# A change to a kernel

A Trainium2 kernel in Tile. Each change is traced through the code before it is run; then its result is given, and at the end why.

## The reference

~~~python
import numpy as np
import jax
import jax.numpy as jnp
def _softmax(x, axis=-1):
    return jax.nn.softmax(x, axis=axis)
def _gelu(x):
    return jax.nn.gelu(x, approximate=True)
def _silu(x):
    return jax.nn.silu(x)
def _sigmoid(x):
    return jax.nn.sigmoid(x)
def _layernorm(x, axis=-1, eps=1e-05):
    m = jnp.mean(x, axis=axis, keepdims=True)
    v = jnp.var(x, axis=axis, keepdims=True)
    return (x - m) / jnp.sqrt(v + eps)
def _scatter_add(tgt, idx, src, axis=0):
    return tgt.at[idx].add(src)
def _segment_sum(src, seg, n):
    return jax.ops.segment_sum(src, seg, n)
kernel_name = 'mk_prb_d1_jaxref_r4_6e888b'
def setup_inputs(seed: int=0):
    np.random.seed(seed)
    _w = jnp.asarray
    def _L0_attn_setup():
        import jax, jax.numpy as jnp
        import numpy as np
        D_MODEL = 256
        N_HEADS = 16
        HEAD_DIM = D_MODEL // N_HEADS
        BATCH = 2
        SEQ = 512
        def _alibi_bias(seq_len, n_heads, dtype):
            slopes = 1.0 / 2.0 ** (jnp.arange(n_heads, dtype=dtype) / n_heads)
            rel = jnp.arange(seq_len, dtype=dtype)[None, :] - jnp.arange(seq_len, dtype=dtype)[:, None]
            return slopes[:, None, None] * rel[None, :, :]
        key = jax.random.key(seed)
        ks = jax.random.split(key, 9)
        s = 0.02
        return {'x': jax.random.normal(ks[0], (BATCH, SEQ, D_MODEL), dtype=jnp.float32), 'Wq': jax.random.normal(ks[1], (D_MODEL, D_MODEL), dtype=jnp.float32) * s, 'bq': jnp.zeros((D_MODEL,), dtype=jnp.float32), 'Wk': jax.random.normal(ks[2], (D_MODEL, D_MODEL), dtype=jnp.float32) * s, 'bk': jnp.zeros((D_MODEL,), dtype=jnp.float32), 'Wv': jax.random.normal(ks[3], (D_MODEL, D_MODEL), dtype=jnp.float32) * s, 'bv': jnp.zeros((D_MODEL,), dtype=jnp.float32), 'Wo': jax.random.normal(ks[4], (D_MODEL, D_MODEL), dtype=jnp.float32) * s, 'bo': jnpp_zeros() if False else jnp.zeros((D_MODEL,), dtype=jnp.float32)}
    _L0_attn_in = _L0_attn_setup()
    def _L0_ffn_setup():
        import jax, jax.numpy as jnp
        import numpy as np
        B, T, C = (4, 512, 256)
        E = 8
        K = 2
        H = 352
        HS = 352 * 2
        key = jax.random.key(seed)
        k = jax.random.split(key, 8)
        s = 0.02
        return {'x': jax.random.normal(k[0], (B, T, C), jnp.float32), 'Wg': jax.random.normal(k[1], (C, E), jnp.float32) * s, 'W1': jax.random.normal(k[2], (E, C, H), jnp.float32) * s, 'W2': jax.random.normal(k[3], (E, C, H), jnp.float32) * s, 'W3': jax.random.normal(k[4], (E, H, C), jnp.float32) * s, 'Ws1': jax.random.normal(k[5], (C, HS), jnp.float32) * s, 'Ws2': jax.random.normal(k[6], (C, HS), jnp.float32) * s, 'Ws3': jax.random.normal(k[7], (HS, C), jnp.float32) * s}
    _L0_ffn_in = _L0_ffn_setup()
    _d = {'L0_attn_x': _L0_attn_in['x'], 'L0_attn_Wq': _L0_attn_in['Wq'], 'L0_attn_bq': _L0_attn_in['bq'], 'L0_attn_Wk': _L0_attn_in['Wk'], 'L0_attn_bk': _L0_attn_in['bk'], 'L0_attn_Wv': _L0_attn_in['Wv'], 'L0_attn_bv': _L0_attn_in['bv'], 'L0_attn_Wo': _L0_attn_in['Wo'], 'L0_attn_bo': _L0_attn_in['bo'], 'L0_ffn_Wg': _L0_ffn_in['Wg'], 'L0_ffn_W1': _L0_ffn_in['W1'], 'L0_ffn_W2': _L0_ffn_in['W2'], 'L0_ffn_W3': _L0_ffn_in['W3'], 'L0_ffn_Ws1': _L0_ffn_in['Ws1'], 'L0_ffn_Ws2': _L0_ffn_in['Ws2'], 'L0_ffn_Ws3': _L0_ffn_in['Ws3']}
    _x0 = _d['L0_attn_x']
    _d['L0_attn_x'] = jax.random.normal(jax.random.fold_in(jax.random.key(seed), 1), (8, 1024, 256), dtype=_x0.dtype)
    del _x0
    return _d
def reference(L0_attn_x, L0_attn_Wq, L0_attn_bq, L0_attn_Wk, L0_attn_bk, L0_attn_Wv, L0_attn_bv, L0_attn_Wo, L0_attn_bo, L0_ffn_Wg, L0_ffn_W1, L0_ffn_W2, L0_ffn_W3, L0_ffn_Ws1, L0_ffn_Ws2, L0_ffn_Ws3):
    def _L0_attn_ref(x, Wq, bq, Wk, bk, Wv, bv, Wo, bo):
        import jax, jax.numpy as jnp
        import numpy as np
        D_MODEL = 256
        N_HEADS = 16
        HEAD_DIM = D_MODEL // N_HEADS
        BATCH = 2
        SEQ = 512
        def _alibi_bias(seq_len, n_heads, dtype):
            slopes = 1.0 / 2.0 ** (jnp.arange(n_heads, dtype=dtype) / n_heads)
            rel = jnp.arange(seq_len, dtype=dtype)[None, :] - jnp.arange(seq_len, dtype=dtype)[:, None]
            return slopes[:, None, None] * rel[None, :, :]
        B, S, D = x.shape
        H, Hd = (N_HEADS, HEAD_DIM)
        scale = Hd ** (-0.5)
        Q = (x @ Wq + bq).reshape(B, S, H, Hd)
        K = (x @ Wk + bk).reshape(B, S, H, Hd)
        V = (x @ Wv + bv).reshape(B, S, H, Hd)
        scores = jnp.einsum('bqhd,bkhd->bhqk', Q, K) * scale
        scores = scores + _alibi_bias(S, H, x.dtype)[None]
        attn = jax.nn.softmax(scores, axis=-1)
        out = jnp.einsum('bhqk,bkhd->bqhd', attn, V).reshape(B, S, D)
        return out @ Wo + bo
    def _L0_ffn_ref(x, Wg, W1, W2, W3, Ws1, Ws2, Ws3):
        import jax, jax.numpy as jnp
        import numpy as np
        B, T, C = (4, 512, 256)
        E = 8
        K = 2
        H = 352
        HS = 352 * 2
        b, t, c = x.shape
        xf = x.reshape(-1, c)
        n = xf.shape[0]
        router = xf @ Wg
        top_logits, idx = jax.lax.top_k(router, K)
        probs = jax.nn.softmax(top_logits.astype(jnp.float32), axis=-1).astype(x.dtype)
        w = jnp.zeros((n, E), x.dtype).at[jnp.arange(n)[:, None], idx].add(probs)
        h = jax.nn.silu(jnp.einsum('tc,ech->eth', xf, W1)) * jnp.einsum('tc,ech->eth', xf, W2)
        y = jnp.einsum('eth,ehc,te->tc', h, W3, w)
        y = y.reshape(b, t, c)
        hs = jax.nn.silu(xf @ Ws1) * (xf @ Ws2)
        y = y + (hs @ Ws3).reshape(b, t, c)
        return y
    x = L0_attn_x
    xn = _layernorm(x, axis=-1)
    x = x + _L0_attn_ref(xn, L0_attn_Wq, L0_attn_bq, L0_attn_Wk, L0_attn_bk, L0_attn_Wv, L0_attn_bv, L0_attn_Wo, L0_attn_bo) + _L0_ffn_ref(xn, L0_ffn_Wg, L0_ffn_W1, L0_ffn_W2, L0_ffn_W3, L0_ffn_Ws1, L0_ffn_Ws2, L0_ffn_Ws3)
    return x
_drawn_inputs = setup_inputs
def setup_inputs(seed=0):
    import zlib
    import numpy as np
    out = dict(_drawn_inputs(seed))
    spreads = {'L0_attn_bq': (0.0, 2.0),
     'L0_attn_bk': (0.0, 2.0),
     'L0_attn_bv': (0.0, 0.392),
     'L0_attn_bo': (0.0, 0.1)}
    factors = {'L0_attn_Wq': 8.0,
     'L0_attn_Wk': 8.0,
     'L0_ffn_Wg': 4.662,
     'L0_ffn_W1': 4.072,
     'L0_ffn_W2': 4.033,
     'L0_ffn_W3': 4.029,
     'L0_ffn_Ws1': 3.24,
     'L0_ffn_Ws2': 3.211,
     'L0_ffn_Ws3': 3.213}
    for name, (base, spread) in spreads.items():
        noise = np.random.default_rng([zlib.crc32(name.encode()), seed]).standard_normal(out[name].shape)
        drawn = base * np.exp(spread * noise) if base else spread * noise
        out[name] = jnp.asarray(drawn.astype(out[name].dtype))
    for name, factor in factors.items():
        out[name] = (out[name] * factor).astype(out[name].dtype)
    return out
~~~

## The kernel

This version passes the check below. Parts that the changes do not touch are left out, as marked.

~~~python
import heapq
from contextlib import ExitStack, nullcontext
import concourse.bass as bass
import concourse.tile as tile
from concourse import mybir
from concourse.masks import make_identity
from concourse._compat import with_exitstack
F32 = mybir.dt.float32
F32R = mybir.dt.float32r
I32 = mybir.dt.int32
U32 = mybir.dt.uint32
AF = mybir.ActivationFunctionType
ALU = mybir.AluOpType
AX = mybir.AxisListType
PSUM = bass.MemoryType.PSUM
DRAM = bass.MemoryType.DRAM
D = 256
H = 16
HD = 16
S = 1024
E = 8
HID = 352
GRP = 256
EPS = 1e-5
BLK = ((0, 128), (128, 128), (256, 96))
W1O, W2O, W3O = 0, 2 * HID, 4 * HID
PARTS = ((0, 0), (1, 0), (0, 1))
KROWS = 50
NSLOT = 4
ET = mybir.EngineType
ORDERED = {ET.PE}
# ... lines 32 to 38 stand in the diff
MXG = 620
STG = 1000
PQ = 2
LC = 4
# ... lines 43 to 48 stand in the diff
SLOW = 1
NSI = (2,6)
PJ0 = 1
PJ1 = 2
LEAD = 3
MIX = 'nnpnns'
BUFS = {"w12": 2, "oh": 3, "ln": 2}
LNW = 3 * HID
@with_exitstack
def block_kernel(ctx: ExitStack, tc, x, Wq, bq, Wk, bk, Wv, bv, Wo, bo,
                 Wg, W1, W2, W3, Ws1, Ws2, Ws3, out):
    nc = tc.nc
    NB = x.shape[0]
    NT = NB * S
    T = NT // 128
# ... lines 64 to 66 left out
    def nc_pool_dma(out, in_):
        return nc.gpsimd.dma_start(out=f32(out), in_=f32(in_))
    def dma(out, in_):
        return nc.sync.dma_start(out=f32(out), in_=f32(in_))
    if ORDERED:
        ctx.enter_context(tc.manual_schedule(engines=ORDERED))
    const = ctx.enter_context(tc.tile_pool(name="const", bufs=1))
    sb = ctx.enter_context(tc.tile_pool(name="sb", bufs=2))
    ps = ctx.enter_context(tc.tile_pool(name="ps", bufs=2, space=PSUM))
    dr = ctx.enter_context(tc.tile_pool(name="dr", bufs=1, space=DRAM))
    def gen_bank(shape, name):
        return ps.tile(shape, F32, tag="gen", bufs=3, name=name)
    w12d = dr.tile([E + 2, 128, 2 * W3O], F32R, name="w12d")
    w3d = dr.tile([E + 2, 128, 6 * D], F32R, name="w3d")
    qkd = [dr.tile([2, D, 3, S], F32R, name=f"qkd{b}") for b in range(NB)]
    vd = [dr.tile([128, 8, H, HD + 1], F32, name=f"vd{b}") for b in range(NB)]
    base = [dr.tile([128, 8, D], F32, name=f"base{b}") for b in range(NB)]
    xhd = [dr.tile([128, 8, D], F32, name=f"xhd{b}") for b in range(NB)]
# ... lines 85 to 98 stand in the diff
        return sb.tile([128, 4 * D if tag == "ln" else LNW], F32, tag=tag,
                       bufs=2 if tag == "ln" else 1, name=name)
# ... lines 101 to 131 stand in the diff
        nc.gpsimd.memset(sl[:, h:h + 1], 1.0 / 2.0 ** (h / H))
    sl2 = slope.rearrange("o (h t) -> o h t", t=2)
    shi = sb.tile([1, H], F32R, tag="mx", bufs=2, name="shi")
# ... lines 135 to 170 stand in the diff
    gexp = const.tile([1, NG], I32, name="gexp")
    wo = const.tile([128, 2, 2, D], F32R, name="wo")
    bob = const.tile([128, D], F32, name="bob")
    def later_constants():
        wos = sb.tile([128, 2, D], F32, tag="xs", bufs=XSB, name="wos")
        for j in range(4):
            for i in range(2):
                r = 32 * j + HD * i
                dma(out=wos[r:r + HD],
# ... lines 180 to 189 stand in the diff
        p = gen_bank([128, 2, GRP], "tp")
        for c in range(2):
            for k in range(2):
                nc.tensor.transpose(p[:, c, k * 128:(k + 1) * 128],
                                    src[:, k, c * 128:(c + 1) * 128], ident)
        nc.scalar.copy(xt[:, 0], p)
        nc.vector.tensor_tensor(xt[:, 1], p, xt[:, 0].bitcast(F32), ALU.subtract)
        return xt
    def ln_half(b, q, xt):
        stats = sb.tile([128, 4, 6], F32, tag="lns", bufs=2, name="stats")
        mv = sb.tile([128, 4, 2], F32, tag="lnm", bufs=2, name="mv")
# ... lines 201 to 206 stand in the diff
        ri = r.bitcast(I32)
# ... lines 208 to 214 stand in the diff
        for k in range(4):
# ... lines 216 to 228 stand in the diff
        p = gen_bank([128, 2, GRP], "qp")
        for qk, w in enumerate((wq, wk)):
            n = 0
            for c in range(2):
                for (pa, pb) in PARTS:
                    nc.tensor.matmul(p[:, qk], w[:, pa, c, m * 128:(m + 1) * 128], xt[:, pb, c],
                                     start=n == 0, stop=n == 5)
                    n += 1
        t = sb.tile([128, 2, GRP], F32, tag="t", bufs=3, name="qf")
        nc.vector.tensor_tensor(t, p, bqk[:, m].unsqueeze(2).to_broadcast([128, 2, GRP]), ALU.add)
        st = sb.tile([128, 2, 2, GRP], F32R, tag="qs", bufs=2, name="qs")
        nc.scalar.copy(st[:, 0], t)
        lo_engine().tensor_tensor(st[:, 1], t, st[:, 0].bitcast(F32), ALU.subtract)
        ms, us = slice(m * 128, (m + 1) * 128), slice(u * GRP, (u + 1) * GRP)
        for qk in range(2):
            hi = 0 if qk == 0 else 1
            dma(out=qkd[b][qk, ms, hi:hi + 2, us],
                in_=st[:, 0, qk].unsqueeze(1).to_broadcast([128, 2, GRP]))
            dma(out=qkd[b][qk, ms, 2 if qk == 0 else 0, us], in_=st[:, 1, qk])
        yield 1310
    def project_v(b, u, xt):
# ... lines 250 to 254 left out
        for k in range(2):
            p = gen_bank([128, D + E], "vp")
            n = 0
            for c in range(2):
                for (pa, pb) in PARTS:
                    nc.tensor.matmul(p, xt[:, pa, c, k * 128:(k + 1) * 128], wv[:, pb, c],
                                     start=n == 0, stop=n == 5)
                    n += 1
            nc.vector.tensor_tensor(vs[:, k, :, 0:HD], p[:, :D].rearrange("p (h d) -> p h d", d=HD),
                                    bvb.rearrange("p (h d) -> p h d", d=HD), ALU.add)
            nc.vector.tensor_copy(logits[:, 8 * b + 2 * u + k], p[:, D:])
            if k == 1 and b > 1:
                dma(out=vd[b][:, 2 * u:2 * u + 2], in_=vs)
            yield 675
    projected = set()
    def norm(first):
        halves = [(b, q) for b in range(NB) for q in range(2)]
        nts, xhs = dict(enumerate(first)), {}
        def load(h):
# ... lines 274 to 310 stand in the diff
        t = 8 * b + 2 * g + h // 2
        i = t % NSLOT
        assert loaded[i, 0] == loaded[i, 1] == t
        return qst[i], kst[i], 64 * (h % 2)
    def load_slot(t, kdma=None, only=(0, 1)):
        if t >= 8 * NB:
            return
        b, s = divmod(t, 8)
        m, s = divmod(s, 4)
# ... lines 320 to 326 stand in the diff
                    out=dst[64 * j:64 * j + 3 * HD],
                    in_=qkd[b][qk, HD * hh:HD * hh + HD].rearrange("d r s -> (d r) s"))
                if qk == 0:
                    dma(out=dst[64 * j + 48:64 * j + 50], in_=qext[2 * hh:2 * hh + 2])
    maxed = set()
    def rowmax(b, g, qh):
        mx = sb.tile([128, 2, 4, 4], F32, tag="mx", bufs=2, name="mx")
        for s in range(2):
            for qb in range(4):
                for hf in range(2):
                    for h in (2 * s, 2 * s + 1):
                        q, k, r0 = stack(b, g, h)
                        p = ps.tile([128, 512], F32, tag="mx", bufs=2, name="mxp")
                        q0 = qh * 512 + qb * 128
                        nc.tensor.matmul(p, q[r0:r0 + KROWS, q0:q0 + 128],
                                         k[r0:r0 + KROWS, hf * 512:(hf + 1) * 512],
                                         start=True, stop=True)
                        nc.vector.tensor_reduce(mx[:, hf, h, qb:qb + 1], p, AX.X, ALU.max,
                                                negate=True)
                        yield 216
        maxed.add((b, g, qh))
        nm = sb.tile([128, 16], F32, tag="nm", bufs=2, name="nm")
        nc.vector.tensor_tensor(nm.rearrange("p (h q) -> p h q", q=4), mx[:, 0], mx[:, 1], ALU.min)
        yield 0
        p = gen_bank([16, 128], "nmt")
        nc.tensor.transpose(p, nm, ident)
        hl = sb.tile([16, 2, 128], F32R, tag="nmr", bufs=1, name="nmr")
        nc.scalar.copy(hl[:, 0], p)
        nc.vector.tensor_tensor(hl[:, 1], p, hl[:, 0].bitcast(F32), ALU.subtract)
        md = dr.tile([2, 16, 128], F32R, tag="md", bufs=2, name="md")
        dma(out=md.rearrange("r q t -> q r t"), in_=hl)
        for h in range(4):
            q, k, r0 = stack(b, g, h)
            dma(out=q[r0 + 50:r0 + 52, qh * 512:(qh + 1) * 512],
                in_=md[:, 4 * h:4 * h + 4].rearrange("r q t -> r (q t)"))
        yield 110
# ... lines 363 to 365 left out
    def scores(b, g, qh, kb, h):
        q, k, r0 = stack(b, g, h)
        p = ps.tile([128, 512], F32, tag="st", bufs=2, name="st")
# ... lines 369 to 379 left out
    def normalize(b, g, qh):
        ot = sb.tile([128, 16, 32], F32, tag="t", bufs=3, name="ot")
        nc.vector.transpose(ot.rearrange("p k t -> p (k t)"), o)
        rc = sb.tile([128, 16], F32, tag="rc16", bufs=2, name="rcp")
# ... lines 384 to 391 left out
        oh = sb.tile([128, 2, 512], F32R, tag="oh", bufs=3, name="oh")
        nc.scalar.copy(oh[:, 0], on2)
        lo_engine().tensor_tensor(oh[:, 1], on2, oh[:, 0].bitcast(F32), ALU.subtract)
        ohs[b, g // 2, qh] = oh
    def outproj(b, qh, tp):
        p = gen_bank([128, 2, D], "op")
        for k in range(2):
            t0 = (2 * tp + k) * 128
            n = 0
            for pr in range(2):
                for pa, pb in PARTS:
                    nc.tensor.matmul(p[:, k], ohs[b, pr, qh][:, pa, t0:t0 + 128], wo[:, pb, pr],
# ... lines 404 to 412 stand in the diff
    adding = set()
    xv = [x[b].rearrange("(t p) d -> p t d", p=128) for b in range(NB)]
    outv = [out[b].rearrange("(t p) d -> p t d", p=128) for b in range(NB)]
    def load_base(b, u, parts=1):
        assert (b, u) not in adding
        n = parts_left.get((b, u), 3)
        bs = sb.tile([128, 2, D], F32, tag="xs", bufs=XSB, name="bs")
        dma(out=bs, in_=(xv if n == 3 else base)[b][:, 2 * u:2 * u + 2])
        parts_left[b, u] = n - parts
        return bs, (base if n > parts else outv)[b][:, 2 * u:2 * u + 2]
    def w12_tile(name):
        return sb.tile([128, 2, W3O], F32R, tag="w12", bufs=2, name=name)
    def w3_tile(name):
        return sb.tile([128, 2, 3 * D], F32R, tag="w3", bufs=2, name=name)
    def flat(t):
        return t.rearrange("p t n -> p (t n)")
    def prep(e):
# ... lines 430 to 433 left out
        for src, dst, o0, stride in jobs:
            m, n = src.shape
            t = ln_tile("wp", "wp")
            st = t[:, 0:n]
            wb = t[:, n:3 * n].bitcast(F32R).rearrange("p (t n) -> p t n", t=2)
            if m < 128:
                nc.gpsimd.memset(st[m:128], 0.0)
            dma(out=st[:m], in_=src)
            split(wb[:, 0], wb[:, 1], st)
            dma(out=dst.rearrange("p (t n) -> p t n", n=stride)[:, :, o0:o0 + n], in_=wb)
            yield 1
    def shared_at(i, c, n):
        if n == 5:
            return c, 10 * 128
        if i == 0:
            return (0, (3 * c + n) * 128) if n < 3 else (1, (2 * c + n - 3) * 128)
        return (0, (6 + 2 * c + n) * 128) if n < 2 else (1, (4 + 3 * c + n - 2) * 128)
# ... lines 451 to 485 stand in the diff
    def route():
# ... lines 487 to 493 stand in the diff
        smt = sb.tile([128, 4, T], F32, tag="rsm", bufs=1, name="smt")
        sm = [smt[:, i] for i in range(4)]
        m1, m2, i1, r1 = sm
        ei = sb.tile([128, E], I32, tag="rei", bufs=1, name="ei")
        nc.gpsimd.iota(ei, pattern=[[1, E]], base=0, channel_multiplier=0)
# ... lines 499 to 501 left out
        nc.vector.tensor_scalar(em, ef, -float(E), None, ALU.add)
        def eb(t):
            return t.unsqueeze(1).to_broadcast([128, T, E])
        def tb(t):
            return t.unsqueeze(2).to_broadcast([128, T, E])
        def argtop(src, m, oh):
            nc.vector.tensor_reduce(m, src, AX.X, ALU.max)
            nc.vector.tensor_tensor(w, src, tb(m), ALU.is_equal)
            nc.vector.tensor_tensor(w, w, eb(em), ALU.mult)
# ... lines 511 to 518 stand in the diff
        nc.vector.reciprocal(prob[:, 0], m1)
        nc.vector.tensor_tensor(prob[:, 1], m2, prob[:, 0], ALU.mult)
        nc.vector.tensor_tensor(w, oh1, oh2, ALU.add)
        upper = sb.tile([128, 128], F32, tag="rup", bufs=1, name="upper")
        nc.gpsimd.memset(upper, 1.0)
        nc.gpsimd.affine_select(out=upper, in_=upper, pattern=[[1, 128]], compare_op=ALU.is_gt,
                                fill=0.0, base=0, channel_multiplier=-1)
        yield 1
        pre = ps.tile([128, n], F32, tag="mx", bufs=2, name="pre")
        nc.tensor.matmul(pre, upper, w.rearrange("p t e -> p (t e)"), start=True, stop=True)
        tot = ps.tile([128, n], F32, tag="mx", bufs=2, name="tot")
        nc.tensor.matmul(tot, ones.bitcast(F32), w.rearrange("p t e -> p (t e)"), start=True, stop=True)
        nc.vector.tensor_copy(cum, tot.rearrange("p (t e) -> p t e", e=E))
        nc.vector.tensor_tensor(w, pre.rearrange("p (t e) -> p t e", e=E), cum, ALU.subtract)
        a, c = cum, u
        step = 1
        while step < T:
            nc.vector.tensor_copy(c[:, 0:step], a[:, 0:step])
# ... lines 537 to 543 stand in the diff
        end = sb.tile([128, 2, E], F32, tag="rend", bufs=1, name="end")
        pad = sb.tile([128, E], F32, tag="rpad", bufs=1, name="pad")
        nc.vector.tensor_copy(pad, cnt)
        nc.vector.tensor_copy(end[:, 0], pad)
        ea, eo = end[:, 0], end[:, 1]
        for step in (1, 2, 4):
            nc.vector.tensor_copy(eo[:, 0:step], ea[:, 0:step])
            nc.vector.tensor_tensor(eo[:, step:], ea[:, step:], ea[:, :E - step], ALU.add)
            ea, eo = eo, ea
        nc.vector.tensor_tensor(eo, ea, pad, ALU.subtract)
        zi = sb.tile([128, 2, E], F32, tag="rzf", bufs=1, name="zi")
        pi = sb.tile([128, 1], I32, tag="rpi", bufs=1, name="pi")
        pf = sb.tile([128, 1], F32, tag="rpf", bufs=1, name="pf")
        nc.gpsimd.iota(pi, pattern=[[0, 1]], base=0, channel_multiplier=1)
        nc.vector.tensor_copy(pf, pi)
        for k in range(2):
# ... lines 560 to 571 stand in the diff
        nc.vector.tensor_copy(gf, gi)
        ge = ln_tile("ge", "wp")[0:1, 0:NG * E].rearrange("p (g e) -> p g e", e=E)
        nc.vector.tensor_tensor(ge, gf.unsqueeze(2).to_broadcast([1, NG, E]),
                                ea[0:1].unsqueeze(1).to_broadcast([1, NG, E]), ALU.is_ge)
        nc.vector.tensor_reduce(gf, ge, AX.X, ALU.add)
# ... lines 577 to 580 left out
    def scatter_rows(group, jobs):
        done = []
        for ix, src in jobs:
            ins = nc.gpsimd.indirect_dma_start(
                out=xsd[:, :], out_offset=bass.IndirectOffsetOnAxis(ap=ix, axis=0),
                in_=src, in_offset=None).ins
            if done:
                tc.declare_no_dep(ins, group=group, reason="rows of different slots")
            if fence:
                tc.add_manual_dep(ins, fence[0].name, SYNC, reason="rows of xsd")
            tc.add_to_no_dep_group(group, ins)
            done.append(ins)
            yield
        f = sb.tile([1, 8], F32, tag="rgd", bufs=2, name="done")
        fence[:] = [nc.gpsimd.memset(f, 0.0).ins]
# ... lines 596 to 602 stand in the diff
            pass
        def jobs():
            def load(t):
                xr = ln_tile("xr", t // 4)[:, :4 * D].rearrange("p (t d) -> p t d", d=D)
# ... lines 607 to 609 left out
            for t in range(0, T, 4):
                nxt = load(t + 4) if t + 4 < T else None
# ... lines 612 to 614 left out
                xr = nxt
        yield from scatter_rows("tokens", jobs())
    def gated(p, m, hh, n, stacked=False):
# ... lines 618 to 621 left out
        h = sb.tile([128, GRP], F32, tag="h1", bufs=3, name="h")
        nc.vector.scalar_tensor_tensor(h[:m], t[:m], 0.5, b, ALU.mult, ALU.mult)
        hi = hh[:m, 0, n]
# ... lines 625 to 663 left out
        return sb.tile([128, 2, 3, GRP], F32R, tag="hhl", bufs=2, name="hh")
# ... lines 665 to 674 left out
    def experts(after):
        last = []
        w12, w3, xs, xts, hhs = {}, {}, {}, {}, {}
# ... lines 678 to 684 left out
        def load_x(g):
            if g < NG:
                xs[g] = ln_tile("xs", g)[:, :2 * D].rearrange("p (k d) -> p k d", d=D)
                ins = (dma if g > 4 else nc_pool_dma)(out=xs[g], in_=xsd[g * GRP:(g + 1) * GRP].rearrange("(k p) d -> p k d", p=128))
                tc.add_manual_dep(ins.ins, fence[0].name, SYNC, reason="rows of xsd")
# ... lines 690 to 698 left out
            load(g, w12, w12d, w12_tile("w12"))
            load(g, w3, w3d, w3_tile("w3"))
# ... lines 701 to 708 left out
                    load(g + 1, w3, w3d, w3_tile("w3"))
# ... lines 710 to 718 left out
                load(g + 2, w12, w12d, w12_tile("w12"))
# ... lines 720 to 741 left out
    def load_xt(b, u):
        xt = sb.tile([128, 2, 2, GRP], F32R, tag="xT", bufs=XTB, name="xtu")
        dma(out=xt, in_=xtd[b][:, :, :, u * GRP:(u + 1) * GRP])
        return xt
    def shared(todo, weights, others=None, resident={}):
        w12, w3 = zip(*weights)
# ... lines 748 to 751 left out
        def finish(b, u, p, hh, end):
            bs, dst = load_base(b, u, 2 if end else 1)
# ... lines 754 to 761 left out
        def alone():
            if pending:
                b, u, end = pending.pop()
                bs, dst = load_base(b, u)
# ... lines 766 to 774 left out
        for i, (b, u) in enumerate(todo):
# ... lines 776 to 792 left out
            yield from shared_hidden(xts[i], w12, hb, 5)
            last = (b, u, p, hb, end)
        yield from finish(*last)
        while others or pending:
            alone()
            yield 1
    def load_shared(weights, i):
        e, k = divmod(i, 2)
        t = (w12_tile, w3_tile)[k]("ws")
        dma(out=flat(t), in_=(w12d, w3d)[k][E + e])
        if not k:
            weights.append([])
# ... lines 805 to 826 stand in the diff
    def filler():
        sh = shared(early, weights, None, xts0) if early else iter(())
        for i in range(16):
            if i in NSI:
                next(ns, None)
            c = next(sh, None)
            if c is not None:
                yield c
            if i == LS:
                with tc.issue_after(ln_dma[0]):
                    for t in range(2, 4):
                        load_slot(t)
# ... lines 839 to 842 left out
        while more:
# ... lines 844 to 847 left out
            for step in MIX:
                gen = {"s": sh, "n": ns, "p": pr}[step]
# ... lines 850 to 855 left out
        for _ in route():
# ... lines 857 to 861 left out
        scattering.append(1)
        for c in sh:
            yield c
            for _ in range(SCP):
                next(sc, None)
        for _ in sc:
            pass
        scattering.clear()
        ws = []
        first = {}
        def after(i):
            if i == 0 and rest:
                first[rest[0]] = load_xt(*rest[0])
# ... lines 875 to 883 stand in the diff
    fl = filler()
    if NB == 1:
        drain(fl)
    units = [(b, g, qh, kb) for b in range(NB) for g in range(4) for qh in range(2) for kb in range(8)]
    def fill(n):
        for _ in range(n):
# ... lines 890 to 897 stand in the diff
    fast = (NB * 64 - SLOW * slow) / (NB * 64 - slow)
    def at(i):
        return tau * (SLOW * min(i, slow) + fast * max(0, i - slow))
    def due(t, f, kind=None):
        heapq.heappush(events, (t, len(seen), f, kind))
        seen.append(0)
    seen = []
    es = {}
    def front(n, half):
        def f():
            u = units[n]
            es.setdefault(n, [])
            assert u[:3] in maxed, (u, clock[0] / tau)
# ... lines 911 to 924 left out
    def back(n):
        def f():
            b, g, qh, kb = units[n]
# ... lines 928 to 935 left out
    apart = {"mx": MXG, "st": STG}
    last = dict.fromkeys(apart, -1e9)
    def chain(gen, i, step, kind=None):
        def f():
            c = next(gen, None)
            if c is None:
                return 0
            if c == 0:
                due(clock[0] + 2500, f)
            else:
                i[0] += step
                due(at(i[0]), f, kind)
# ... lines 948 to 957 stand in the diff
        def f():
            load_slot(t, None, (qk,))
            return 0
        return f
    for n, (b, g, qh, kb) in enumerate(units):
        due(at(n), front(n, 0), "st")
        due(at(n + .5), front(n, 1), "st")
        due(at(n + 1) + 700, back(n))
        if kb == 0 and n + 16 < len(units):
# ... lines 967 to 973 stand in the diff
        clock[0] = t if c is None else clock[0] + c
    while events:
        t, i, f, kind = heapq.heappop(events)
        if clock[0] < t:
# ... lines 978 to 980 left out
        if kind and clock[0] < last[kind] + apart[kind]:
            held = [(t, i, f, kind)]
            while events and events[0][0] <= clock[0] and held[-1][3] == kind:
                held.append(heapq.heappop(events))
            t, i, f, kind = held.pop() if held[-1][3] != kind else held.pop(0)
            for h in held:
# ... lines 987 to 994 left out
    drain(fl)
# ... lines 996 to 998 left out
def kernel(**inputs):
# ... lines 1000 to 1006 left out
    for name in _INS:
        a = _np.ascontiguousarray(inputs[name])
        arrays[f"in_{name}_dram"] = a
        args.append(nc.dram_tensor(f"in_{name}_dram", a.shape, _mybir.dt.from_np(a.dtype), kind="ExternalInput").ap())
    args.append(nc.dram_tensor("out_0_dram", inputs['L0_attn_x'].shape, F32, kind="ExternalOutput").ap())
# ... lines 1012 to 1015 left out
~~~

## The check

Each version is built for the chip and then run in the instruction-level simulator with its race detector on. The run must end, and the outputs must be finite and agree with the reference within bounds. A version can fail by a data race, a semaphore race, a deadlock, NaN or inf, wrong values, a read of memory that it has not written, or a refusal by the build. The simulator fills memory that was never written with NaN and refuses most reads of bytes that still belong to an earlier tile. Tile gives a tile its slot at its first write; tiles of one tag take their slots in the order in which the code first writes them, while other ready work may be reordered; a deadlock over slots is found when the kernel is built.

## Change 1, to the kernel above

~~~diff
--- before.py
+++ after.py
@@ -32,7 +32,7 @@
 XSB = 3
 EB = 6
 EARLY = 5
-TF = 1
+TF = 1.01
 SCP = 2
 SPR = .5
 LATE = 1000
@@ -43,6 +43,14 @@
 LS = 4
 RW = 12
 NPAUSE = 1
+PRE = {ET.Activation,ET.SP,ET.DVE,ET.Pool}
+KP = 3
+KS = 0
+PX = 3
+HPO = 1000
+KE = 3
+WARM = 20
+LQ = 0
 XTN = 2
 XTB = 3
 SLOWN = 64
@@ -85,14 +93,18 @@
     xtd = [dr.tile([128, 2, 2, S], F32R, name=f"xtd{b}") for b in range(NB)]
     xsd = dr.tile([NG * GRP, D], F32, name="xsd")
     yd = dr.tile([NG * GRP, D], F32, name="yd")
-    ident = const.tile([128, 128], F32, name="ident")
-    make_identity(nc, ident)
+    prologue = ExitStack()
+    prologue.enter_context(tc.manual_schedule(engines=PRE))
     scattering = []
     def lo_engine():
         return nc.vector if scattering else nc.gpsimd
-    def split(hi, lo, src, eng=nc.vector):
-        nc.scalar.copy(hi, src)
-        eng.tensor_tensor(lo, src, hi.bitcast(F32), ALU.subtract)
+    def split(hi, lo, src, eng=nc.vector, scale=None):
+        if scale is None:
+            nc.scalar.copy(hi, src)
+            eng.tensor_tensor(lo, src, hi.bitcast(F32), ALU.subtract)
+        else:
+            nc.scalar.activation(hi, src, AF.Copy, scale=scale)
+            eng.scalar_tensor_tensor(lo, src, scale, hi.bitcast(F32), ALU.mult, ALU.subtract)
     def ln_tile(name, tag="ln"):
         i = tag if isinstance(tag, int) else None
         tag = tag if i is None else ("ln", "wp", "ln", "wqkv2")[i % 4]
@@ -101,31 +113,59 @@
     ln_dma = []
     def ln_load(b, q):
         nt = ln_tile("xln")[:, :4 * D].rearrange("p (t d) -> p t d", d=D)
-        ln_dma[:] = [dma(out=nt, in_=x[b].rearrange("(t p) d -> p t d", p=128)[:, 4 * q:4 * q + 4]).ins]
+        ln_dma[:] = [(nc_pool_dma if 0 < 2 * b + q - 1 <= LQ else dma)(out=nt, in_=x[b].rearrange("(t p) d -> p t d", p=128)[:, 4 * q:4 * q + 4]).ins]
         return nt
     ln0 = [ln_load(0, q) for q in range(2)]
-    wqkv = []
+    wsts = []
     for i, w in enumerate((Wq, Wk, Wv)):
         n = D + E if i == 2 else D
         st = (sb.tile([128, 2, n], F32, tag="t", bufs=3, name="wst") if i == 2 else
               sb.tile([128, 2, n], F32, tag="xs", bufs=XSB, name="wst"))
         dma(out=st[:, :, :D], in_=w.rearrange("(c p) n -> p c n", p=128))
-        if i == 0:
-            nc.gpsimd.tensor_scalar(st, st, HD ** -0.5, None, ALU.mult)
         if i == 2:
             dma(out=st[:, :, D:], in_=Wg.rearrange("(c p) e -> p c e", p=128))
-        wt = sb.tile([128, 2, 2, n], F32R, tag=f"wqkv{i}", bufs=1, name="wt")
-        split(wt[:, 0], wt[:, 1], st, nc.gpsimd)
-        wqkv.append(wt)
-    wq, wk, wv = wqkv
+        wsts.append(st)
     bqk = const.tile([128, 2, 2], F32, name="bqk")
     dma(out=bqk[:, :, 0], in_=bq.rearrange("(c p) -> p c", p=128))
     dma(out=bqk[:, :, 1], in_=bk.rearrange("(c p) -> p c", p=128))
-    nc.gpsimd.tensor_scalar(bqk[:, :, 0], bqk[:, :, 0], HD ** -0.5, None, ALU.mult)
     bvb = const.tile([128, D], F32, name="bvb")
     dma(out=bvb, in_=bv.partition_broadcast(128))
+    resident = []
+    for w in (Ws1, Ws2):
+        st = sb.tile([128, 2, 2 * HID], F32, tag="hhl", bufs=2, name="wst")
+        dma(out=st, in_=w.rearrange("(c p) n -> p c n", p=128))
+        resident.append(st)
+    for j in range(2):
+        st = sb.tile([128, 3, D], F32, tag="oh", bufs=3, name="wst3")
+        r0 = 384 * j
+        m = 3 if j == 0 else 2
+        dma(out=st[:, 0:m], in_=Ws3[r0:r0 + 128 * m].rearrange("(c p) n -> p c n", p=128))
+        if j == 1:
+            for r in range(2):
+                dma(out=st[64 * r:64 * r + 64, 2], in_=Ws3[640:704])
+        resident.append(st)
+    ones = const.tile([128, 128], F32R, name="ones")
+    one = sb.tile([128, 128], F32, tag="h1", bufs=3, name="one")
+    nc.vector.memset(one, 1.0)
+    nc.vector.tensor_copy(ones, one)
+    warm = ps.tile([128, 512], F32, tag="st", bufs=2, name="warm")
+    for _ in range(WARM):
+        nc.tensor.matmul(warm, ones, ones[:, 0:1].to_broadcast([128, 512]), start=True, stop=True)
+    ident = const.tile([128, 128], F32, name="ident")
+    make_identity(nc, ident)
     qst = [const.tile([128, S], F32R, name=f"qst{i}") for i in range(NSLOT)]
     kst = [const.tile([128, S], F32R, name=f"kst{i}") for i in range(NSLOT)]
+    qext = dr.tile([2 * H, S], F32R, name="qext")
+    kext = dr.tile([4, S], F32R, name="kext")
+    one2 = sb.tile([2, 512], F32R, tag="e", bufs=EB, name="one2")
+    nc.gpsimd.memset(one2.bitcast(F32), 1.0)
+    for hf in range(2):
+        pos = sb.tile([2, 512], F32R, tag="e", bufs=EB, name="pos")
+        posi = sb.tile([2, 512], I32, tag="e", bufs=EB, name="posi")
+        nc.gpsimd.iota(posi, pattern=[[1, 512]], base=1 - S + 512 * hf, channel_multiplier=0)
+        nc.vector.tensor_copy(pos, posi)
+        dma(out=kext[0:2, hf * 512:(hf + 1) * 512], in_=pos)
+        dma(out=kext[2:4, hf * 512:(hf + 1) * 512], in_=one2)
     slope = sb.tile([1, 2 * H], F32, tag="nm", bufs=2, name="slope")
     sl = sb.tile([1, H], F32, tag="nm", bufs=2, name="sl")
     for h in range(H):
@@ -135,36 +175,28 @@
     nc.scalar.copy(shi, sl)
     nc.gpsimd.tensor_copy(sl2[:, :, 0], shi.bitcast(F32))
     nc.gpsimd.tensor_tensor(sl2[:, :, 1], sl, shi.bitcast(F32), ALU.subtract)
-    qext = dr.tile([2 * H, S], F32R, name="qext")
-    kext = dr.tile([4, S], F32R, name="kext")
-    onerow = sb.tile([1, 512], F32, tag="t", bufs=3, name="onerow")
-    nc.gpsimd.memset(onerow, 1.0)
-    def slopes():
-        for hf in range(2):
-            p = gen_bank([2 * H, 512], "slp")
-            nc.tensor.matmul(p, slope, onerow, start=True, stop=True)
-            qes = sb.tile([2 * H, 512], F32R, tag="e", bufs=EB, name="qes")
-            nc.scalar.copy(qes, p)
-            dma(out=qext[:, hf * 512:(hf + 1) * 512], in_=qes)
-    one2 = sb.tile([2, 512], F32R, tag="e", bufs=EB, name="one2")
-    nc.gpsimd.memset(one2.bitcast(F32), 1.0)
-    for hf in range(2):
-        pos = sb.tile([2, 512], F32R, tag="e", bufs=EB, name="pos")
-        posi = sb.tile([2, 512], I32, tag="e", bufs=EB, name="posi")
-        nc.gpsimd.iota(posi, pattern=[[1, 512]], base=1 - S + 512 * hf, channel_multiplier=0)
-        nc.gpsimd.tensor_copy(pos, posi)
-        dma(out=kext[0:2, hf * 512:(hf + 1) * 512], in_=pos)
-        dma(out=kext[2:4, hf * 512:(hf + 1) * 512], in_=one2)
-    for i in range(NSLOT):
-        for j in range(2):
-            dma(out=kst[i][64 * j + 48:64 * j + 52], in_=kext[:, :])
+    sld = dr.tile([2 * H, 1], F32, name="sld")
+    slc = sb.tile([2 * H, 1], F32, tag="rc", bufs=1, name="slc")
+    dma(out=sld.rearrange("(o h) t -> o (h t)", o=1), in_=slope)
+    def extra_rows():
+        for i in range(NSLOT):
+            for j in range(2):
+                dma(out=kst[i][64 * j + 48:64 * j + 52], in_=kext[:, :])
+    wqkv = []
+    for i, st in enumerate(wsts):
+        wt = sb.tile([128, 2, 2, st.shape[2]], F32R, tag=f"wqkv{i}", bufs=1, name="wt")
+        split(wt[:, 0], wt[:, 1], st, nc.gpsimd if i else nc.vector, HD ** -0.5 if i == 0 else None)
+        wqkv.append(wt)
+    wq, wk, wv = wqkv
+    nc.gpsimd.tensor_scalar(bqk[:, :, 0], bqk[:, :, 0], HD ** -0.5, None, ALU.mult)
     vt = [const.tile([128, 8, H, HD + 1], F32, name=f"vt{i}") for i in range(2)]
     for v in vt:
         nc.gpsimd.memset(v[:, :, :, HD], 1.0)
-    ones = const.tile([128, 128], F32R, name="ones")
-    one = sb.tile([128, 128], F32, tag="h1", bufs=3, name="one")
-    nc.vector.memset(one, 1.0)
-    nc.vector.tensor_copy(ones, one)
+    def slopes():
+        qes = sb.tile([2 * H, 512], F32R, tag="e", bufs=EB, name="qes")
+        nc.vector.tensor_copy(qes, slc.to_broadcast([2 * H, 512]))
+        for hf in range(2):
+            dma(out=qext[:, hf * 512:(hf + 1) * 512], in_=qes)
     zslots = const.tile([128, 2, E], U32, name="zslots")
     slots = const.tile([128, 2, T], U32, name="slots")
     prob = const.tile([128, 2, T], F32, name="prob")
@@ -180,10 +212,13 @@
                     in_=Wo.rearrange("(p i j d) n -> i j d p n", i=2, j=4, d=HD)[i, j])
         split(wo[:, 0], wo[:, 1], wos)
         dma(out=bob, in_=bo.partition_broadcast(128))
-        zt = sb.tile([128, 2, D], F32, tag="e", bufs=EB, name="zt")
+        zt = sb.tile([128, 2, D], F32, tag="oh", bufs=3, name="zt")
         nc.gpsimd.memset(zt, 0.0)
         for g in range(2 * NT // GRP, NG):
             dma(out=xsd[g * GRP:(g + 1) * GRP].rearrange("(k p) d -> p k d", p=128), in_=zt)
+    def drain(gen):
+        for _ in gen:
+            pass
     logits = sb.tile([128, T, E], F32, tag="gy0", bufs=1, name="logits")
     def transpose_split(src, name, tag="xT", bufs=XTB):
         xt = sb.tile([128, 2, 2, GRP], F32R, tag=tag, bufs=bufs, name=name)
@@ -201,6 +236,7 @@
         for k in range(4):
             nc.vector.bn_stats(stats[:, k], xt[:, k])
             nc.vector.bn_aggr(mv[:, k], stats[:, k])
+        yield
         ve = sb.tile([128, 4], F32, tag="ln1", bufs=2, name="ve")
         nc.vector.tensor_scalar(ve, mv[:, :, 1], EPS, None, ALU.add)
         r = sb.tile([128, 4], F32, tag="ln2", bufs=2, name="r")
@@ -208,7 +244,7 @@
         nc.vector.tensor_scalar(ri, ve.bitcast(I32), 1, None, ALU.logical_shift_right)
         nc.vector.tensor_scalar(ri, ri, -1.0, float(0x5F3759DF), ALU.mult, ALU.add)
         w = sb.tile([128, 4], F32, tag="ln3", bufs=2, name="w")
-        for _ in range(4):
+        for _ in range(3):
             nc.vector.tensor_tensor(w, r, r, ALU.mult)
             nc.vector.scalar_tensor_tensor(w, w, -0.5, ve, ALU.mult, ALU.mult)
             nc.vector.scalar_tensor_tensor(r, w, 1.5, r, ALU.add, ALU.mult)
@@ -216,13 +252,12 @@
             nc.vector.tensor_scalar(xt[:, k], xt[:, k], mv[:, k, 0:1], r[:, k:k + 1],
                                     ALU.subtract, ALU.mult)
         dma(out=xhd[b][:, 4 * q:4 * q + 4], in_=xt)
-        return xt
     def transposed(b, u, xh):
         src = xh[:, 2 * (u % 2):2 * (u % 2) + 2]
-        if b == 0:
-            xtt = xts0[b, u] = transpose_split(src, "xtt")
-        else:
-            xtt = transpose_split(src, "xtt", "xTn", XTN)
+        if b == 0 and u > 0:
+            xts0[b, u] = transpose_split(src, "xtt")
+            return xts0[b, u]
+        xtt = transpose_split(src, "xtt", "xTn", XTN)
         dma(out=xtd[b][:, :, :, u * GRP:(u + 1) * GRP], in_=xtt)
         return xtt
     def project_qk(b, m, u, xt):
@@ -274,37 +309,46 @@
             if h < len(halves):
                 nts[h] = ln_load(*halves[h])
         def ln(h):
-            if h < len(halves):
-                xhs[h] = ln_half(*halves[h], nts.pop(h))
-        ln(0)
-        xtt = None
+            if h < len(halves) and h not in xhs:
+                xhs[h] = nts.pop(h)
+                return ln_half(*halves[h], xhs[h])
+            return iter(())
+        drain(ln(0))
+        second = ln(1)
+        next(second)
+        xtt, held = None, []
         todo = [(h, u) for h in range(len(halves)) for u in (2 * halves[h][1], 2 * halves[h][1] + 1)]
         for i, (h, u) in enumerate(todo):
             b = halves[h][0]
             if xtt is None:
                 xtt = transposed(b, u, xhs[h])
+                if i == 0:
+                    drain(second)
                 yield 460
             yield from project_qk(b, 0, u, xtt)
-            if u % 2 == 0:
-                ln(h + 1)
-            else:
+            projected.add((b, u, 0))
+            if u % 2 == 1:
                 load(h + 2)
-            def ahead():
-                if i + 1 < len(todo) and (b, u) != (0, 3):
+            elif i != 2:
+                drain(ln(h + 1))
+            def ahead(late=False):
+                if i + 1 < len(todo) and (late or (b, u) != (0, 3)):
                     hn, un = todo[i + 1]
                     return transposed(halves[hn][0], un, xhs[hn])
-            nxt = None
-            if b == 0 or XTN > 1:
-                nxt = ahead()
-                yield 460
+            nxt = ahead()
+            yield 460
             yield from project_v(b, u, xtt)
-            yield from project_qk(b, 1, u, xtt)
-            projected.add((b, u))
-            if b and XTN == 1:
-                nxt = ahead()
-                yield 460
-                for _ in range(NPAUSE):
-                    yield 1
+            held.append((u, xtt))
+            if b or u == 3:
+                if b == 0:
+                    drain(ln(2))
+                for u, xtt in held:
+                    yield from project_qk(b, 1, u, xtt)
+                    projected.add((b, u, 1))
+                held.clear()
+                if nxt is None:
+                    nxt = ahead(True)
+                    yield 460
             xtt = nxt
     loaded = {}
     def stack(b, g, h):
@@ -320,7 +364,7 @@
         for qk in only:
             dst = (qst, kst)[qk][t % NSLOT]
             loaded[t % NSLOT, qk] = 8 * b + 4 * m + s
-            assert (b, 3) in projected
+            assert (b, 3, m) in projected
             for j in range(2):
                 hh = 8 * m + 2 * s + j
                 (kdma if qk and kdma else dma)(
@@ -404,9 +448,10 @@
                                      start=n == 0, stop=n == 5)
                     n += 1
         t0 = 4 * qh + 2 * tp
-        bs, dst = load_base(b, t0 // 2)
+        with tc.high_priority(offset=HPO):
+            bs, dst = load_base(b, t0 // 2)
+            nc.vector.tensor_tensor(bs, bs, p, ALU.add)
         lo_engine().tensor_tensor(bs, bs, bob.unsqueeze(1).to_broadcast([128, 2, D]), ALU.add)
-        nc.vector.tensor_tensor(bs, bs, p, ALU.add)
         dma(out=dst, in_=bs)
         return 1310
     parts_left = {}
@@ -451,35 +496,30 @@
     def prep_resident():
         w12 = [w12_tile("w12p") for _ in range(2)]
         w3 = [w3_tile("w3p") for _ in range(2)]
-        sts = []
-        for w in (Ws1, Ws2):
-            st = sb.tile([128, 2, 2 * HID], F32, tag="hhl", bufs=2, name="wst")
-            dma(out=st, in_=w.rearrange("(c p) n -> p c n", p=128))
-            sts.append(st)
+        sts = resident
+        yield list(zip(w12, w3))
         def chunks(i, n0, n1):
             j, w0 = shared_at(i, 0, n0)
             n = (n1 - n0) * 128
             dst = w12[j][:, :, w0:w0 + 2 * n].rearrange("p t (c n) -> p t c n", c=2)
             split(dst[:, 0], dst[:, 1], sts[i][:, :, n0 * 128:n1 * 128])
         chunks(0, 0, 3)
+        yield
         chunks(1, 0, 2)
+        yield
         chunks(1, 2, 5)
+        yield
         chunks(0, 3, 5)
+        yield
         for c in range(2):
             j, w0 = shared_at(0, c, 5)
             for i in range(2):
                 dst = w12[j][:, :, w0 + 64 * i:w0 + 64 * (i + 1)]
                 split(dst[:, 0], dst[:, 1], sts[i][:, c, 640:704])
+            yield
         for j in range(2):
-            st = sb.tile([128, 3, D], F32, tag="oh", bufs=3, name="wst3")
-            r0 = 384 * j
-            m = 3 if j == 0 else 2
-            dma(out=st[:, 0:m], in_=Ws3[r0:r0 + 128 * m].rearrange("(c p) n -> p c n", p=128))
-            if j == 1:
-                for r in range(2):
-                    dma(out=st[64 * r:64 * r + 64, 2], in_=Ws3[640:704])
-            split(w3[j][:, 0], w3[j][:, 1], flat(st))
-        return list(zip(w12, w3))
+            split(w3[j][:, 0], w3[j][:, 1], flat(sts[2 + j]))
+            yield
     def keep(e, weights):
         dma(out=w12d[e], in_=flat(weights[0]))
         dma(out=w3d[e], in_=flat(weights[1]))
@@ -487,7 +527,7 @@
         n = T * E
         big = [ln_tile(f"rt{i}", 2 * i + 1) for i in range(2)]
         buf = [bt[:, i * n:(i + 1) * n] for bt in big for i in range(2)]
-        buf.append(sb.tile([128, n], F32, tag="e", bufs=EB, name="rt4"))
+        buf.append(sb.tile([128, n], F32, tag="wqkv1", bufs=1, name="rt4"))
         oh1, oh2, w, cum, u = (bt.rearrange("p (t e) -> p t e", e=E) for bt in buf)
         L2 = cum
         L = logits
@@ -511,8 +551,10 @@
             nc.vector.tensor_reduce(i1, w, AX.X, ALU.min)
             nc.vector.tensor_tensor(oh, eb(em), tb(i1), ALU.is_equal)
         argtop(L, m1, oh1)
+        yield 1
         nc.vector.scalar_tensor_tensor(L2, oh1, -3.0e38, L, ALU.mult, ALU.add)
         argtop(L2, m2, oh2)
+        yield 1
         nc.vector.tensor_tensor(m2, m2, m1, ALU.subtract)
         nc.scalar.activation(m2, m2, AF.Exp)
         nc.vector.tensor_scalar(m1, m2, 1.0, None, ALU.add)
@@ -537,7 +579,8 @@
             nc.vector.tensor_tensor(c[:, step:], a[:, step:], a[:, :T - step], ALU.add)
             a, c = c, a
             step *= 2
-        yield 1
+            if step in (8, T):
+                yield 1
         cnt = sb.tile([128, E], I32, tag="rc", bufs=1, name="cnt")
         nc.vector.tensor_scalar(cnt, a[:, T - 1], float(GRP - 1), None, ALU.add)
         nc.vector.tensor_scalar(cnt, cnt, ~(GRP - 1), None, ALU.bitwise_and)
@@ -560,12 +603,14 @@
             nc.vector.tensor_scalar(zi[:, k], ea, float(-GRP), 0.0, ALU.add, ALU.max)
             nc.vector.tensor_scalar(zi[:, k], zi[:, k], pf, 128.0 * k, ALU.add, ALU.add)
         nc.vector.tensor_copy(zslots, zi)
+        yield 1
         nc.vector.tensor_tensor(c, a, w, ALU.add)
         nc.vector.tensor_tensor(c, c, eb(eo), ALU.add)
         for i, oh in enumerate((oh1, oh2)):
             nc.vector.tensor_tensor(w, c, oh, ALU.mult)
             nc.vector.tensor_reduce(r1, w, AX.X, ALU.add)
             nc.vector.tensor_copy(slots[:, i], r1)
+            yield 1
         gi = sb.tile([1, NG], I32, tag="rgi", bufs=1, name="gi")
         nc.gpsimd.iota(gi, pattern=[[GRP, NG]], base=0, channel_multiplier=0)
         gf = sb.tile([1, NG], F32, tag="rgf", bufs=1, name="gf")
@@ -596,7 +641,7 @@
         for ins in done:
             tc.add_manual_dep(fence[0], ins.name, SYNC, reason="rows of xsd")
     def scatter():
-        zt = sb.tile([128, D], F32, tag="e", bufs=EB, name="zs")
+        zt = sb.tile([128, D], F32, tag="wqkv0", bufs=1, name="zs")
         nc.gpsimd.memset(zt, 0.0)
         for _ in scatter_rows("zeros", ((zslots[:, k, e:e + 1], zt)
                                         for e in range(E) for k in range(2))):
@@ -805,22 +850,30 @@
         weights[-1].append(t)
     def units_of(batches):
         return [(b, u) for b in batches for u in range(4)]
-    NE = min(EARLY, NB - 1)
-    early, rest = units_of(range(NE)), units_of(range(NE, NB))
+    NE = min(EARLY, 4 * (NB - 1))
+    early, rest = units_of(range(NB))[:NE], units_of(range(NB))[:NE - 1:-1]
     xts0 = {}
     ns = norm(ln0)
-    k = 0
-    while (0, 3) not in projected:
+    k, done = 0, []
+    parts = prep_resident()
+    weights = next(parts)
+    while len(done) < PX:
         next(ns)
         k += 1
-        if k == 3:
-            weights = prep_resident()
-        if k == 12:
+        if k > KP:
+            next(parts, None)
+        if (0, 3, 0) in projected:
+            done.append(1)
+        if k == KE:
+            dma(out=slc, in_=sld[:, :])
+        if len(done) == 1:
             slopes()
-    del xts0[0, 0]
+            for t in range(2):
+                load_slot(t, nc_pool_dma if t < PQ else None)
+    drain(parts)
+    extra_rows()
+    prologue.close()
     early = early[1:4] + early[:1] + early[4:]
-    for t in range(2):
-        load_slot(t, nc_pool_dma if t < PQ else None)
     def preps():
         for e in range(E):
             yield from prep(e)
@@ -875,9 +928,6 @@
             load_shared(ws, i)
         yield from experts(after)
         yield from shared(rest, ws, early[::-1], first)
-    def drain(gen):
-        for _ in gen:
-            pass
     norms = (NB - 1) * 4 * 4430
     total = TF * (norms + NG * 6400 + NB * 4 * 10900)
     total += NB * 64 * (8 * 216 + 940)
@@ -890,8 +940,8 @@
             next(fl, None)
     fill(12)
     for qh in range(2):
-        for _ in rowmax(0, 0, qh):
-            fill(1)
+        for c in rowmax(0, 0, qh):
+            fill(1 if c else 5)
     events = []
     tau = total / (NB * 64)
     slow = min(SLOWN, NB * 32)
@@ -948,10 +998,10 @@
             return c
         i = [i]
         due(at(i[0]), f, kind)
-    def load_v(b):
+    def load_v(b, t):
         def f():
-            assert (b, 3) in projected
-            dma(out=vt[b % 2].rearrange("p t h d -> p t (h d)"), in_=vd[b].rearrange("p t h d -> p t (h d)"))
+            assert (b, 3, 1) in projected
+            dma(out=vt[b % 2][:, t].rearrange("p h d -> p (h d)"), in_=vd[b][:, t].rearrange("p h d -> p (h d)"))
             return 0
         return f
     def loads(t, qk):
@@ -967,7 +1017,8 @@
             chain(rowmax(*units[n + 16][:3]), n + LEAD, 1 / 4, "mx")
         if qh == 0 and kb == 0:
             if g == 0 and 0 < b < NB - 1:
-                due(at(n + 2), load_v(b + 1))
+                for t in range(8):
+                    due(at(n + 2 + 4 * t), load_v(b + 1, t))
     clock = [0.0]
     def filler_or_wait(t):
         c = next(fl, None)
~~~

### Trace

1. The hunks in order.
- Constants: `TF`, `PRE`, `KP=3`, `PX=3`, `HPO`, `KE=3`, `WARM=20`, `LQ=0`.
- A `prologue` under `manual_schedule(engines=PRE)`; `split` gains `scale`.
- `ln_load` picks its queue by `LQ`.
- Wq/Wk/Wv loads (tags `xs`, `t`) part from their splits; Ws1/Ws2 (`hhl`) and Ws3 (`oh`) loads move up; `warm` matmuls (PSUM `st`); `kext` (tag `e`).
- Slopes go through DRAM `sld` and `slc` (tag `rc`); `extra_rows` is deferred.
- `zt` moves to `oh`.
- `ln_half` becomes a generator, 3 Newton steps.
- `transposed`: unit (0,0) takes `xTn`, others of batch 0 skip `xtd`.
- `norm` holds batch 0's `m=1` projections; `projected` keys gain `m`.
- `outproj` adds reorder under `high_priority`.
- `prep_resident` becomes a generator.
- `rt4` takes `wqkv1`, `zs` takes `wqkv0`; `route` gains yields.
- `NE`, `early`, `rest`, prologue driver; `fill(1 if c else 5)`; `load_v` per `t`.

2. `LQ`: `0 < 2*b+q-1 <= 0` never holds, so every load uses `dma`.

3. `warm`: `ones` is written by `tensor_copy(ones, one)` first. The output is 512 fp32, one bank, each matmul `start=True`. The moving operand is an SBUF F32R view with step 0 in the free dim, dim 0 intact; the Trainium skill does not say whether the build takes it. This stays a build risk.

4. `split` with `scale`: only `i == 0` passes it, with `nc.vector`. 0.25 is a power of two, so `lo = src*0.25 - hi` matches the old pre-scaled value. Both inputs start at partition 0. `bqk[:, :, 0]` is still scaled once. Three Newton steps take the seed's few-percent error through about 1e-3 and 1e-6 to fp32 rounding.

5. The driver, by `k`. k=1: `ln(0)`, stats of half 1, transpose u0 (`xTn`), `drain(second)`. k=2: qk(m0,u0); `ln(1)` is empty as `1 in xhs`. k=3: transpose u1 (`xT`); `dma(slc, sld)`. k=4,5: v(u0). k=6: qk(u1). k=7: `load(2)`, transpose u2. k=8,9: v. k=10: qk(u2). k=11: `i == 2` skips `ln`, transpose u3. k=12,13: v. k=14: qk(u3). k=15: `projected.add((0,3,0))`, `load(3)`, `ahead()` gives None, `done` is 1: `slopes()` and slots 0,1. k=16,17: v(u3), `done` reaches 3, exit. `slopes()` runs once, after `slc` is loaded from `sld`, which the `slope` DMA wrote, and before `load_slot` reads `qext`. The eight steps of `parts` fall on k=4 to 11.

6. Do slots deadlock under forced order? `xT` has 3 slots for u1,u2,u3, and `xTn` holds u0. `ln` has 2: `load(2)` needs half 0's tile, last read by the u1 transpose at k=3 and its `xhd` store, both earlier. `load(3)` needs half 1's, last read at k=11. Tag `e`: `one2`, `pos`, `posi` twice make 5; `qes` is the sixth of 6. Tag `t`: the Wv staging is read by its split before the third `qf`. `oh`: two Ws3 tiles plus `zt` fill 3, and both are split by k=11. `rc`: `slc` is last read at k=15, long before `cnt`. `sld` precedes `slc` on SP, and `sl`, `shi`, `sl2` precede on Pool and ACT. Every release is traced ahead of its taker.

7. After the prologue: `drain(ln(2))`, then qk(m1) for u0..u3, then `ahead(True)` takes the second `xTn` slot for (1,0). i=4 runs `ln(3)` on `nts[3]`, loaded at k=15; (1,1) reuses u0's slot after its held projection. `xtt = nxt` survives the shadowing loop. `load_slot(2)`, `(3)` have `m=0`, so `(0,3,0)` suffices. Slots 4 to 7 need `(0,3,1)`: five more `next(ns)`, two from `NSI`, the rest from the `MIX` loop; their due times are left out.

8. `extra_rows` writes `kst` rows 48:52 and 112:116; `load_slot` writes rows 0:48 and 64:112 for `k`. They are disjoint, and both are traced before `rowmax(0,0,0)` reads rows up to 50.

9. `early` and `rest`. `NE = min(5, 28) = 5`, so `early` becomes (0,1),(0,2),(0,3),(0,0),(1,0). `[:4:-1]` gives indices 31 down to 5, (7,3) to (1,1): all 32 units are covered once. Is `xtd` written for each `load_xt`? (0,1..3) are in `xts0`, passed as `resident` to the only `shared` that handles them in full. (0,0) is stored in `xtd[0][...,0:256]` at k=1. (1,0) is stored only at `ahead(True)`, six `next(ns)` after the prologue. When `shared` loads its fifth unit is in left-out lines; with four units of several yields ahead of it, the 16-step loop and `MIX` 'nn' likely come first, but this is not shown. (7,3) is loaded inside `experts`, after `route`. `others = early[::-1]` goes to `alone`, whose printed lines call `load_base`.

10. The held u1 tile: `load_xt(0,0)` needs an `xT` slot, freed only when u1's readers finish, now including qk(m1,u1). PE is in forced order. If `shared` traces matmuls on the loaded (0,0) tile before qk(m1,u1), they wait on a later PE instruction. qk(m1,u0) comes at i=2, qk(m1,u1) at i=6 of `filler`. (0,0) is the fourth unit and 10900 of work per unit spans several yields, so its matmuls fall well after i=6. The prefetch DMA alone only waits, since SP is unordered after `prologue.close()`. The second load, (1,0), waits on qk(m1,u2), traced in the first `MIX` step; its matmuls come later still.

11. `rt4` on `wqkv1`: `n = 64*8 = 512` fp32, 2 KiB, inside the 4 KiB of `wk`. `zs` is 1 KiB inside `wq`'s. Both wait for the last projection; `route` already takes `wqkv2` and reads all `logits`, so projections are traced earlier, given the left-out `while more` exit. `zs` is memset before use; `rt4` is `u`, written by the prefix scan, or with T=64 six steps `cum→u→…→cum`, and `c = u` is rewritten by `a + w`. `step in (8, T)` yields twice. With more yields in `route`, `e` no longer being held removes a slot conflict with the attention tiles.

12. `load_v(b+1, t)` at `n+2+4t`, last at `n+30`, writes `vt[(b+1)%2]`, last read in batch b-1 and next read from `n+64`. `vd` holds all 17 columns as before. The assert `(b,3,1)` is reached at the same point as the old key for `b>0`.

13. `outproj`: `bs + p` then `+ bob` gives the same sum; DVE reads one PSUM input, Pool only SBUF. `high_priority` changes preference, with Tile's dependences kept. Space: new tiles reuse existing tags; `rc` stays 32 B; `wst` and `wst3` keep their tags.

14. Weighing. No printed line gives a certain fault. Open risks, in order met: a build refusal of the broadcast moving operand or a trace-time assert on `(0,3,1)`; a slot cycle from the forced prologue, closed in step 6; a read of `xtd[1]` for (1,0) before its store. The riskiest new access visible is `load_slot` reading `qext`, closed by `slopes()` standing directly before it under `len(done) == 1`. The forecast is a pass.

Verdict before the run: it passes the check (chance of passing: 66 in 100).

### Result

The version passed the check.

## Why change 1 passed

A near version produced NaN or inf:

~~~text
NonfiniteError: qext_178 has 2048 nan elements, 100%
~~~

From that version to this one:

~~~diff
--- before.py
+++ after.py
@@ -868,14 +868,10 @@
             dma(out=slc, in_=sld[:, :])
         if len(done) == 1:
+            slopes()
             for t in range(2):
                 load_slot(t, nc_pool_dma if t < PQ else None)
     drain(parts)
     extra_rows()
-    if KS:
-        prologue.close()
-        slopes()
-    else:
-        slopes()
-        prologue.close()
+    prologue.close()
     early = early[1:4] + early[:1] + early[4:]
     def preps():
~~~

The place most open to a fault is the read of `qext` in `load_slot`: `dma(out=dst[64 * j + 48:64 * j + 50], in_=qext[2 * hh:2 * hh + 2])`. The change moves `load_slot(0)` and `load_slot(1)` into the prologue loop, and the only printed writer of the DRAM tile `qext` is the DMA pair in `slopes()`. The rule comes from the code: Tile draws dependences in the order the code is traced, so a read waits only for writes traced before it.

In the near version `slopes()` stood after `drain(parts)` and `extra_rows()`, so the slot loads under `len(done) == 1` were traced first and read bytes never written, which the simulator fills with NaN. The message fits: one such DMA reads 2 rows of S = 1024, 2048 elements, all NaN in `qext_178`. It does not name the instruction; the first read, `qext[0:2]` for slot 0, is likely.

This version puts `slopes()` directly before the `load_slot` loop. The chain is `slope` to `sld`, `sld` to `slc` at `k == KE`, `slc` to `qes`, and `qes` to both 512-column halves of all 32 rows. On a chip the near version would load stale HBM bytes as the slopes of heads 0 to 3 of batch 0, while those slots hold them (not run).

The trace in hindsight. Step 5 decided it: `slopes()` is traced once, at k=15, after `slc` is loaded at k=3 and before `load_slot` reads `qext`. Step 14 named that access.

Step 10 says "qk(m1,u0) comes at i=2, qk(m1,u1) at i=6 of `filler`". That follows from `NSI = (2,6)` and the printed loop. What rests on left-out lines is the next claim, that `shared` traces its matmuls on the loaded (0,0) tile after i=6. Steps 7, 9 and 11 also rested on left-out lines.

Step 9 miscounts in saying that (1,0) is stored "six `next(ns)` after the prologue": four calls trace the held `m=1` projections, and the fifth adds `(0,3,1)` and runs `ahead(True)`, so the store comes on the fifth. Step 5 lists the empty `ln(1)` under k=2, but it runs at k=3, after the yield of `project_qk`. Neither slip changes the verdict. The pass settles, for the build and the simulator, the broadcast moving operand in `warm`, the `(0,3,1)` assert, the prologue slot order and the `xtd[1]` read.

To carry over. When a load is moved earlier in a traced prologue, list every scratch DRAM tile it reads, side rows included, and check that each tile's writer is traced before the load's new position.
